# A change to a kernel

A Trainium2 kernel in raw Bass. Each change is traced through the code before it is run; then its result is given, and at the end why.

## The inputs

The reference program's inputs, by name, type and shape:

~~~text
x: float32 [128, 64, 128]
ctx_1024: float32 [128, 64, 128]
cond_1024: float32 [128, 128]
L0_xcond_Wq: float32 [128, 128]
L0_xcond_bq: float32 [128]
L0_xcond_Wkv: float32 [128, 256]
L0_xcond_bkv: float32 [256]
L0_xcond_Wp: float32 [128, 128]
L0_xcond_bp: float32 [128]
L0_xcond_Wss_q: float32 [128, 256]
L0_xcond_bss_q: float32 [256]
L0_xcond_Wss_kv: float32 [128, 256]
L0_xcond_bss_kv: float32 [256]
~~~

## The kernel

This version passes the check below. Parts that the changes do not touch are left out, as marked.

~~~python
import concourse.bass as bass
from concourse import mybir
from contextlib import ExitStack
def cross_attention_kernel(
    nc: bass.Bass,
    x: bass.AP,
    ctx_in: bass.AP,
    cond: bass.AP,
    Wq: bass.AP,
    bq: bass.AP,
    Wkv: bass.AP,
    bkv: bass.AP,
# ... lines 13 to 19 left out
):
# ... lines 21 to 25 left out
    B, L, H = x.shape
    NH = 16
    DH = H // NH
    EPS = 1e-5
    SCALE = float(DH) ** -0.5
    P = 128
    HP = NH // 2
    R = 2 * DH
    NP = 4
    GB = 2 * NP
    COLS = GB * L
    GROUPS = B // GB
    Q_TERMS = [0, 0, 0, 1, 1, 2]
    K_TERMS = [0, 1, 2, 0, 1, 0]
    TERMS = len(Q_TERMS)
    SROWS = TERMS * R
    AROWS = SROWS + 4
    NEWTON = 3
    LINKS = 4 + 3 * NEWTON
    MAGIC = 0x5F3759DF
    RING = 3
    LAG = 3
    VC = 32
    x_g = x.rearrange("(g n b) s h -> g (b s) n h", n=NP, b=2)
    c_g = ctx_in.rearrange("(g n b) s h -> g (b s) n h", n=NP, b=2)
    o_g = out.rearrange("(g n b) s h -> g (b s) n h", n=NP, b=2)
    ctx = ExitStack()
    with ctx:
# ... lines 54 to 57 left out
        wq = sb("wq", [P, H])
        wkv = sb("wkv", [P, 2 * H])
        wp = sb("wp", [P, H])
        wq_r = sb("wq_r", [P, H])
        wk_r = sb("wk_r", [P, H])
        wss = sb("wss", [P, 2, 2 * H])
        row_bss = sb("row_bss", [1, 2, 2 * H])
        row_bq = sb("row_bq", [1, H])
        row_bkv = sb("row_bkv", [1, 2 * H])
        row_bq_r = sb("row_bq_r", [1, H])
        row_bk_r = sb("row_bk_r", [1, H])
        bp_all = sb("bp_all", [P, H])
        ones_row = sb("ones_row", [1, P])
        ident = sb("ident", [P, P])
        ident_b = sb("ident_b", [P, P], bf16)
        head_ones = sb("head_ones", [2 * 64, GB, 2, L], bf16)
        cnd = sb("cnd", [P, H])
        sig = sb("sig", [P, H])
        sil = sb("sil", [P, H])
        silT = sb("silT", [P, B])
        ada = sb("ada", [P, 4, B])
        fb = sb("fb", [P, 3, B])
        X = sb("X", [P, RING, NP, H])
        C = sb("C", [P, RING, NP, H])
        XB = sb("XB", [P, RING, NP, H])
# ... lines 83 to 88 left out
        XN = sb("XN", [P, 2 * NP, H])
        xT = sb("xT", [P, COLS])
        cT = sb("cT", [P, COLS])
        qk = sb("qk", [P, 2, COLS])
        qk_res = sb("qk_res", [P, 2, COLS])
        parts = sb("parts", [P, 2, 3, COLS], bf16)
        kspread = sb("kspread", [P, 3, GB, 2, L], bf16)
        QS = [sb(f"QS{i}", [P, HP, COLS], bf16) for i in range(RING)]
        KS = [sb(f"KS{i}", [P, HP, GB, 2 * L], bf16) for i in range(RING)]
        VB = [sb(f"VB{i}", [P, GB, HP, VC]) for i in range(RING)]
        nmax = sb("nmax", [P, 2, HP, NP])
        nmax_b = sb("nmax_b", [P, 2, 2 * HP * NP], bf16)
        nmaxT = sb("nmaxT", [P, P], bf16)
        E = sb("E", [P, 2, COLS])
        U = sb("U", [P, 2, COLS])
        rden = sb("rden", [P, 2, NP * 4, 2])
        ON = sb("ON", [P, NP, 2, 4, 2, DH])
        OT = sb("OT", [P, COLS])
        Y = sb("Y", [P, NP, H])
        def bank(name):
# ... lines 109 to 116 stand in the diff
        ident_zero = sem("ident_zero")
        ident_ready = sem("ident_ready")
        ones_ready = sem("ones_ready")
        zeros_ready = sem("zeros_ready")
        kones_in = sem("kones_in")
# ... lines 122 to 124 left out
        silT_done = sem("silT_done")
        silT_ready = sem("silT_ready")
# ... lines 127 to 130 left out
        x_in, c_in, y_out, m_in = sem("x_in"), sem("c_in"), sem("y_out"), sem("m_in")
        q_in = [sem(f"q_in{i}") for i in range(3)]
        k_in = [sem(f"k_in{i}") for i in range(3)]
        bstat_ready, meanvar_ready = [sem("bstat_ready0"), sem("bstat_ready1")], sem("meanvar_ready")
        root = [sem(f"root{i}") for i in range(LINKS)]
        xn_ready, cn_ready, xb_ready = sem("xn_ready"), sem("cn_ready"), sem("xb_ready")
        s_done = [sem(f"s_done{j}") for j in range(HP)]
        max_done = [sem(f"max_done{j}") for j in range(HP)]
        nmax_hi, nmax_lo = sem("nmax_hi"), sem("nmax_lo")
        mT_done, mT_ready = sem("mT_done"), sem("mT_ready")
        xT_done, cT_done = sem("xT_done"), sem("cT_done")
        xT_ready, cT_ready = sem("xT_ready"), sem("cT_ready")
        q_done, k_done, v_done = sem("q_done"), sem("k_done"), sem("v_done")
        q_ready, k_ready, v_ready = sem("q_ready"), sem("k_ready"), sem("v_ready")
        hi_ready = [sem("q_hi"), sem("k_hi")]
        res_ready = [sem("q_res"), sem("k_res")]
        mid_ready = [sem("q_mid"), sem("k_mid")]
        lo_ready = [sem("q_lo"), sem("k_lo")]
        kspread_ready = [sem(f"kspread_ready{i}") for i in range(3)]
        st_done = [sem(f"st_done{j}") for j in range(HP)]
        exp_done = [sem(f"exp_done{j}") for j in range(HP)]
        pv_done = [sem(f"pv_done{j}") for j in range(HP)]
        u_ready = [sem("u_ready0"), sem("u_ready1")]
        ut_done = [sem("ut_done0"), sem("ut_done1")]
        rden_ready = [sem("rden_ready0"), sem("rden_ready1")]
        on_ready = [sem("on_ready0"), sem("on_ready1")]
# ... lines 157 to 171 stand in the diff
            return (t - 1, slot - LAG, 1) if slot >= LAG else (t - 2, slot - LAG + HP, 2)
        def valued(t, slot):
            return attended(t, slot - 1) if slot else (t - 2, HP - LAG - 1, 2)
        def by_batch(ap):
            return ap.rearrange("p (b s) -> p b s", b=GB)
        def per_batch(src, g):
            return src[:, bass.ds(g * GB, GB)].unsqueeze(2).to_broadcast([P, GB, L])
        def used_up(eng, i, part, t):
            if i == 0:
                eng.wait_ge(q_in[part], 16 * Q_TERMS.count(part) * (t + 1))
            else:
                eng.wait_ge(kspread_ready[part], t + 1)
        block = ctx.enter_context(nc.Block())
        @block.sync
        def _(sp):
            sp.dma_start(cnd[:, :], cond).then_inc(cond_in, 16)
            sp.dma_start(wss[:, 0, :], Wss_q).then_inc(w_in, 16)
            sp.dma_start(wss[:, 1, :], Wss_kv).then_inc(w_in, 16)
            sp.dma_start(row_bss[:, 0, :], bss_q.unsqueeze(0)).then_inc(w_in, 16)
            sp.dma_start(row_bss[:, 1, :], bss_kv.unsqueeze(0)).then_inc(w_in, 16)
            sp.dma_start(X[:, 0], x_g[0]).then_inc(x_in, 16)
            sp.dma_start(C[:, 0], c_g[0]).then_inc(c_in, 16)
            sp.dma_start(wq[:, :], Wq).then_inc(w_in, 16)
            sp.dma_start(wkv[:, :], Wkv).then_inc(w_in, 16)
            sp.dma_start(wp[:, :], Wp).then_inc(w_in, 16)
            sp.dma_start(row_bq[:, :], bq.unsqueeze(0)).then_inc(w_in, 16)
            sp.dma_start(row_bkv[:, :], bkv.unsqueeze(0)).then_inc(w_in, 16)
            sp.dma_start(bp_all[:, :], bp.partition_broadcast(P)).then_inc(w_in, 16)
            sp.wait_ge(ones_ready, 2)
            for i in range(RING):
# ... lines 202 to 225 stand in the diff
            sp.wait_ge(y_out, 16 * GROUPS)
            sp.wait_ge(kones_in, 16 * 4 * RING)
        @block.gpsimd
        def _(pool):
            nc.gpsimd.memset(ident[:, :], 0.0).then_inc(ident_zero, 1)
            nc.gpsimd.memset(ident_b[:, :], 0.0).then_inc(ident_zero, 1)
            pool.wait_ge(ident_zero, 2)
            for m in (ident, ident_b):
# ... lines 234 to 246 stand in the diff
                        nc.gpsimd.tensor_tensor(parts[:, i, 2, :], qk_res[:, i, :], parts[:, i, 1, :],
                                                ALU.subtract).then_inc(lo_ready[i], 1)
                    new = (ring + 1) % RING
                    if late:
                        pool.wait_ge(y_ready, t - 1)
                    nc.gpsimd.tensor_tensor(XB[:, new], X[:, new],
                                            bp_all[:, :].unsqueeze(1).to_broadcast([P, NP, H]),
                                            ALU.add).then_inc(xb_ready, 1)
            steps(pool, step)
        @block.scalar
        def _(act):
            act.wait_ge(cond_in, 16)
            nc.scalar.activation(sig[:, :], cnd[:, :], ACT.Exp, scale=-1.0).then_inc(cond_exp, 1)
            def normalise(g, ring, inputs, n0, ready):
                for n in range(NP):
                    ins = nc.scalar.activation(XN[:, n0 + n, :], inputs[:, ring, n, :], ACT.Identity,
                                               bias=shift[:, n0 + n:n0 + n + 1], scale=rstd[:, n0 + n:n0 + n + 1])
                ins.then_inc(ready, 1)
            def exp(g, j, prev):
                act.wait_ge(st_done[j], g + 1)
                if j >= 2:
                    act.wait_ge(pv_done[j - 2], g + 1)
                elif prev:
                    act.wait_ge(pv_done[j + 6], g)
                nc.scalar.activation(E[:, j % 2, :], T_ps[j % 2][:, :], ACT.Exp, scale=SCALE).then_inc(exp_done[j], 1)
            def unnormalised(g, half, prev):
# ... lines 273 to 289 stand in the diff
                        used_up(act, i, 0, t)
                    nc.scalar.activation(parts[:, i, 0, :], qk[:, i, :], ACT.Copy).then_inc(hi_ready[i], 1)
                def middle(i):
                    act.wait_ge(res_ready[i], t + 2)
                    if maxima:
                        used_up(act, i, 1, t)
                    nc.scalar.activation(parts[:, i, 1, :], qk_res[:, i, :], ACT.Copy).then_inc(mid_ready[i], 1)
                def exp_of_slot(slot):
# ... lines 298 to 342 stand in the diff
                            ins = nc.scalar.activation(
                                v_dst[64 * h2:64 * h2 + 64, :, b, :, h2 * DH:(h2 + 1) * DH],
# ... lines 345 to 361 stand in the diff
            nc.vector.memset(ones_row[:, :], 1.0).then_inc(ones_ready, 1)
            nc.vector.memset(head_ones[:, :, :, :].bitcast(fp32), 0.0).then_inc(cond_dve, 1)
            for v in VB:
                nc.vector.memset(v[:, :, :, :], 0.0).then_inc(cond_dve, 1)
            dve.wait_ge(cond_dve, 1 + RING)
            nc.vector.memset(head_ones[0:HP, :, 0, :], 1.0)
            nc.vector.memset(head_ones[64:64 + HP, :, 1, :], 1.0).then_inc(ones_ready, 1)
            for v in VB:
                nc.vector.memset(v[0:64, :, :, R:R + 1], 1.0)
                nc.vector.memset(v[64:128, :, :, R + 1:R + 2], 1.0).then_inc(cond_dve, 1)
            dve.wait_ge(cond_dve, 1 + 2 * RING)
            nc.vector.memset(kspread[:, :, :, :, :].bitcast(fp32), 0.0).then_inc(zeros_ready, 1)
            dve.wait_ge(w_in, 16 * N_W)
            for dst, src in ((wq_r, wq[:, :]), (wk_r, wkv[:, 0:H]), (row_bq_r, row_bq[:, :]),
                             (row_bk_r, row_bkv[:, 0:H])):
                ins = nc.vector.tensor_copy(dst[:, :].rearrange("i (r hp) -> i r hp", r=R),
                                            src.rearrange("i (hp r) -> i r hp", r=R))
            ins.then_inc(w_ready, 1)
            dve.wait_ge(cond_exp, 1)
            nc.vector.tensor_scalar(sig[:, :], sig[:, :], 1.0, None, ALU.add).then_inc(cond_dve, 1)
            dve.wait_ge(cond_dve, 2 + 2 * RING)
            nc.vector.reciprocal(sig[:, :], sig[:, :]).then_inc(cond_dve, 1)
# ... lines 384 to 396 stand in the diff
            def row_stats(g, ring, inputs, arrived, n0):
                dve.wait_ge(arrived, 16 * (g + 1))
                for n in range(NP):
                    ins = nc.vector.bn_stats(bstat[:, n0 + n, :], inputs[:, ring, n, :])
# ... lines 401 to 407 stand in the diff
                for n in range(2 * NP):
                    ins = nc.vector.bn_aggr(meanvar[:, n, :], bstat[:, n, :])
                ins.then_inc(meanvar_ready, 1)
            def root_link(g, i):
                i32 = mybir.dt.int32
                dve.wait_ge(meanvar_ready if i == 0 else root[i - 1], g + 1)
                if i == 0:
                    ins = nc.vector.tensor_scalar(var_eps[:, :], meanvar[:, :, 1], EPS, None, ALU.add)
                elif i == 1:
                    ins = nc.vector.tensor_scalar(newton[:, 0, :].bitcast(i32), var_eps[:, :].bitcast(i32), 1, None,
                                                  ALU.logical_shift_right)
                elif i == 2:
                    ins = nc.vector.tensor_scalar(rstd[:, :].bitcast(i32), newton[:, 0, :].bitcast(i32),
                                                  -1.0, float(MAGIC), ALU.mult, ALU.add)
                elif i == LINKS - 1:
                    ins = nc.vector.scalar_tensor_tensor(shift[:, :], meanvar[:, :, 0], -1.0, rstd[:, :],
                                                         ALU.mult, ALU.mult)
                elif i % 3 == 0:
                    ins = nc.vector.tensor_tensor(newton[:, 0, :], rstd[:, :], rstd[:, :], ALU.mult)
                elif i % 3 == 1:
                    ins = nc.vector.scalar_tensor_tensor(newton[:, 1, :], newton[:, 0, :], -0.5, var_eps[:, :],
                                                         ALU.mult, ALU.mult)
                else:
# ... lines 431 to 449 stand in the diff
                        dve.wait_ge(hi_ready[i], t + 1)
                        dve.wait_ge(res_ready[i], t + 1)
                    nc.vector.tensor_tensor(by_batch(qk[:, i, :]), by_batch(src[:, :]),
                                            per_batch(fb[:, i, :], t + 1), ALU.add).then_inc(ready, 1)
                def spread(part, ready):
# ... lines 455 to 460 stand in the diff
                    ins.then_inc(kspread_ready[part], 1)
                def maximum(j):
                    dve.wait_ge(s_done[j], t + 1)
                    if j == 0 and early:
                        dve.wait_ge(nmax_lo, t)
                    nc.vector.tensor_reduce(nmax[:, :, j, :].rearrange("p h n -> p n h"),
# ... lines 467 to 473 stand in the diff
                    if since(t, 3):
                        dve.wait_ge(ot_done, t - 2)
                    for h in range(2):
                        ins = nc.vector.tensor_tensor(
                            ON[:, :, half, :, h, :],
                            src[:, :, h * DH:(h + 1) * DH].rearrange("p (n j) d -> p n j d", n=NP),
# ... lines 480 to 549 stand in the diff
                        dve.wait_ge(mT_done, t)
                    flat = nmax[:, :, :, :].rearrange("p h j n -> p (h j n)")
                    nc.vector.tensor_copy(nmax_b[:, 0, :], flat).then_inc(nmax_hi, 1)
                    dve.wait_ge(nmax_hi, t + 1)
                    nc.vector.tensor_tensor(nmax_b[:, 1, :], flat, nmax_b[:, 0, :],
                                            ALU.subtract).then_inc(nmax_lo, 1)
                if late:
                    dve.wait_ge(yp_done, t - 1)
# ... lines 558 to 576 stand in the diff
            ins.then_inc(ada_done, 1)
            pe.wait_ge(ada_ready, 1)
# ... lines 579 to 585 stand in the diff
            pe.wait_ge(fb_ready, 1)
            def scores_k(g, ring, j, prev):
                if j >= 2:
                    pe.wait_ge(exp_done[j - 2], g + 1)
                elif prev:
                    pe.wait_ge(exp_done[j + 6], g)
                for b in range(GB):
                    ins = nc.tensor.matmul(T_ps[j % 2][:, b * L:(b + 1) * L], KS[ring][0:AROWS, j, b, :],
                                           QS[ring][0:AROWS, j, b * L:(b + 1) * L], start=True, stop=True)
# ... lines 595 to 608 stand in the diff
                    elif early:
                        pe.wait_ge(max_done[j + 6], t)
                    for b in range(2):
                        for n in range(NP):
                            c = (2 * n + b) * L
                            ins = nc.tensor.matmul(
                                S_ps[j % 2][64 * b:64 * b + 64, n * 2 * L:(n + 1) * 2 * L],
# ... lines 616 to 726 stand in the diff
_OUTS = [((128, 64, 128), 'float32')]
def kernel(**inputs):
# ... lines 729 to 745 left out
~~~

## The check

Each version is built for the chip and then run in the instruction-level simulator with its race detector on. The run must end, and the outputs must be finite and agree with the reference within bounds. A version can fail by a data race, a semaphore race, a deadlock, NaN or inf, wrong values, a read of memory that it has not written, or a refusal by the build. The simulator fills memory that was never written with NaN and refuses most reads of bytes that still belong to an earlier tile.

## Change 1, to the kernel above

~~~diff
--- before.py
+++ after.py
@@ -109,8 +109,10 @@
             return ctx.enter_context(nc.psum_tensor(name, [P, 512], fp32))
         S_ps = [bank("S0"), bank("S1")]
         T_ps = [bank("T0"), bank("T1")]
-        O_ps = [bank("O0"), bank("O1")]
-        M_ps = [bank("M0"), bank("M1")]
+        O_ps = bank("O")
+        A_ps = bank("bankA")
+        B_ps = bank("bankB")
+        C_ps = bank("bankC")
         w_in = sem("w_in")
         w_ready = sem("w_ready")
         cond_in = sem("cond_in")
@@ -157,15 +159,16 @@
         ot_done, ot_ready, yp_done, y_ready = sem("ot_done"), sem("ot_ready"), sem("yp_done"), sem("y_ready")
         N_W = 10
         def steps(eng, step):
-            first, last = 3, 3 + (GROUPS - 2 - 3) // RING * RING
-            for t in range(-1, first):
-                step(t, t % RING, stats=True, prep=True, maxima=t >= 0, early=t >= 1, late=t >= 2)
-            with eng.Fori(first, last, RING) as t:
+            first, last = 3, 3 + (GROUPS - 3 - 3) // RING * RING
+            for t in range(-2, first):
+                step(t, t % RING, load=True, norm=True, prep=t >= -1, maxima=t >= 0, early=t >= 1, late=t >= 2)
+            with eng.Fori(first, last - RING + 1, RING) as t:
                 for i in range(RING):
-                    step(t + i, (first + i) % RING, stats=True, prep=True, maxima=True, early=True, late=True)
+                    step(t + i, (first + i) % RING, load=True, norm=True, prep=True, maxima=True, early=True,
+                         late=True)
             for t in range(last, GROUPS + 2):
-                step(t, t % RING, stats=t + 2 < GROUPS, prep=t + 1 < GROUPS, maxima=t < GROUPS,
-                     early=t - 1 < GROUPS, late=True)
+                step(t, t % RING, load=t + 3 < GROUPS, norm=t + 2 < GROUPS, prep=t + 1 < GROUPS,
+                     maxima=t < GROUPS, early=t - 1 < GROUPS, late=True)
         def since(t, n):
             return not isinstance(t, int) or t >= n
         def attended(t, slot):
@@ -202,24 +205,35 @@
                 for r in range(4):
                     sp.dma_start(KS[i][SROWS + r:SROWS + r + 1, :, :, :],
                                  head_ones[64 * (r % 2):64 * (r % 2) + HP, :, :, :]).then_inc(kones_in, 16)
-            def step(t, ring, stats, prep, maxima, early, late):
+            def step(t, ring, load, norm, prep, maxima, early, late):
                 if since(t, 3):
                     sp.wait_ge(y_ready, t - 2)
                     sp.dma_start(o_g[t - 3], Y[:, :, :]).then_inc(y_out, 16)
-                if stats:
-                    if since(t, 1):
-                        sp.wait_ge(xb_ready, t)
-                    sp.dma_start(X[:, (ring + 2) % RING], x_g[t + 2]).then_inc(x_in, 16)
-                    sp.dma_start(C[:, (ring + 2) % RING], c_g[t + 2]).then_inc(c_in, 16)
-                if prep:
-                    if late:
-                        sp.wait_ge(st_done[HP - 1], t - 1)
+                if early:
+                    sp.wait_ge(mT_ready, t)
+                    sp.dma_start(QS[(ring - 1) % RING][SROWS:AROWS, :, :], nmaxT[:, :]).then_inc(m_in, 16)
+                def load_inputs():
+                    if since(t, 0):
+                        sp.wait_ge(xb_ready, t + 1)
+                    sp.dma_start(X[:, ring], x_g[t + 3]).then_inc(x_in, 16)
+                    sp.dma_start(C[:, ring], c_g[t + 3]).then_inc(c_in, 16)
+                if load and not prep:
+                    sp.wait_ge(bstat_ready[0], t + 3)
+                    load_inputs()
+                if prep:
                     for part in range(3):
                         sp.wait_ge(kspread_ready[part], t + 2)
                         for term in range(TERMS):
                             if K_TERMS[term] == part:
                                 sp.dma_start(KS[(ring + 1) % RING][term * R:(term + 1) * R, :, :, :],
                                              kspread[:, part, :, :, :]).then_inc(k_in[part], 16)
+                        sp.wait_ge((hi_ready, mid_ready, lo_ready)[part][0], t + 2)
+                        for term in range(TERMS):
+                            if Q_TERMS[term] == part:
+                                sp.dma_start(QS[(ring + 1) % RING][term * R:(term + 1) * R, :, :],
+                                             parts[:, 0, part, :]).then_inc(q_in[part], 16)
+                        if part == 0 and load:
+                            load_inputs()
             steps(sp, step)
             sp.wait_ge(y_ready, GROUPS)
             sp.dma_start(o_g[GROUPS - 1], Y[:, :, :]).then_inc(y_out, 16)
@@ -234,13 +248,13 @@
                 nc.gpsimd.affine_select(out=m[:, :], in_=m[:, :], compare_op=ALU.not_equal, fill=1.0, base=0,
                                         pattern=[[-1, P]], channel_multiplier=1).then_inc(ident_ready, 1)
             pool.wait_ge(w_in, 16 * N_W)
-            def step(t, ring, stats, prep, maxima, early, late):
-                if prep:
-                    for i in range(2):
+            def step(t, ring, load, norm, prep, maxima, early, late):
+                if prep:
+                    for i in (1, 0):
                         pool.wait_ge(hi_ready[i], t + 2)
                         nc.gpsimd.tensor_tensor(qk_res[:, i, :], qk[:, i, :], parts[:, i, 0, :],
                                                 ALU.subtract).then_inc(res_ready[i], 1)
-                    for i in range(2):
+                    for i in (1, 0):
                         pool.wait_ge(mid_ready[i], t + 2)
                         if maxima:
                             used_up(pool, i, 2, t)
@@ -273,17 +287,9 @@
                 act.wait_ge(pv_done[4 * half + 3], g + 1)
                 if prev:
                     act.wait_ge(ut_done[half], g)
-                nc.scalar.activation(U[:, half, :], O_ps[half][:, :], ACT.Copy).then_inc(u_ready[half], 1)
-            act.wait_ge(root[-1], 1)
-            normalise(0, 0, X, 0, xn_ready)
-            normalise(0, 0, C, NP, cn_ready)
-            def step(t, ring, stats, prep, maxima, early, late):
+                nc.scalar.activation(U[:, half, :], O_ps[:, :], ACT.Copy).then_inc(u_ready[half], 1)
+            def step(t, ring, load, norm, prep, maxima, early, late):
                 new = (ring + 1) % RING
-                def q_stack(part):
-                    for term in range(TERMS):
-                        if Q_TERMS[term] == part:
-                            act.dma_start(QS[new][term * R:(term + 1) * R, :, :],
-                                          parts[:, 0, part, :]).then_inc(q_in[part], 16)
                 def first(i):
                     act.wait_ge((q_ready, k_ready)[i], t + 2)
                     if maxima:
@@ -298,45 +304,40 @@
                     g, j, behind = attended(t, slot)
                     if early if behind == 1 else late:
                         exp(g, j, since(t, behind + 1))
+                exp_of_slot(0)
                 if early:
                     act.wait_ge(mT_done, t)
                     if late:
                         act.wait_ge(m_in, 16 * (t - 1))
-                    nc.scalar.activation(nmaxT[:, :], M_ps[1][:, 0:P // 2].bitcast(bf16),
+                    nc.scalar.activation(nmaxT[:, :], B_ps[:, 0:P // 2].bitcast(bf16),
                                          ACT.Copy).then_inc(mT_ready, 1)
-                    act.wait_ge(mT_ready, t)
-                    act.dma_start(QS[(ring - 1) % RING][SROWS:AROWS, :, :], nmaxT[:, :]).then_inc(m_in, 16)
-                exp_of_slot(0)
-                if late:
-                    unnormalised(t - 2, 0, since(t, 3))
                 exp_of_slot(1)
+                if prep:
+                    first(1)
                 exp_of_slot(2)
                 if prep:
                     first(0)
-                    if late:
-                        act.wait_ge(st_done[HP - 1], t - 1)
-                    act.wait_ge(hi_ready[0], t + 2)
-                    q_stack(0)
                 exp_of_slot(3)
-                if prep:
-                    first(1)
                 if late:
                     unnormalised(t - 2, 1, since(t, 3))
                 if prep:
+                    middle(1)
+                exp_of_slot(4)
+                if norm:
+                    act.wait_ge(root[-1], t + 3)
+                    if prep:
+                        act.wait_ge(cT_done, t + 2)
+                    normalise(t + 2, (ring + 2) % RING, C, NP, cn_ready)
+                if prep:
                     middle(0)
-                exp_of_slot(4)
-                if prep:
-                    act.wait_ge(mid_ready[0], t + 2)
-                    q_stack(1)
                 exp_of_slot(5)
                 if prep:
-                    middle(1)
                     act.wait_ge(v_done, t + 2)
                     if not maxima:
                         act.wait_ge(zeros_ready, 1)
                     if late:
                         act.wait_ge(pv_done[HP - 1], t - 1)
-                    v_src = M_ps[0][:, :].rearrange("p (n hp h2 d) -> p n hp h2 d", n=NP, hp=HP, h2=2)
+                    v_src = A_ps[:, :].rearrange("p (n hp h2 d) -> p n hp h2 d", n=NP, hp=HP, h2=2)
                     v_dst = VB[new][:, :, :, :].rearrange("p (n b) hp c -> p n b hp c", b=2)
                     for b in range(2):
                         for h2 in range(2):
@@ -345,17 +346,13 @@
                                 v_src[64 * b:64 * b + 64, :, :, h2, :], ACT.Copy)
                     ins.then_inc(v_ready, 1)
                 exp_of_slot(6)
-                if stats:
-                    act.wait_ge(root[-1], t + 3)
-                    act.wait_ge(xT_done, t + 2)
+                if norm:
+                    if prep:
+                        act.wait_ge(xT_done, t + 2)
                     normalise(t + 2, (ring + 2) % RING, X, 0, xn_ready)
                 exp_of_slot(7)
-                if prep:
-                    act.wait_ge(lo_ready[0], t + 2)
-                    q_stack(2)
-                if stats:
-                    act.wait_ge(cT_done, t + 2)
-                    normalise(t + 2, (ring + 2) % RING, C, NP, cn_ready)
+                if early:
+                    unnormalised(t - 1, 0, late)
             steps(act, step)
         @block.vector
         def _(dve):
@@ -384,13 +381,13 @@
             dve.wait_ge(cond_dve, 3 + 2 * RING)
             nc.vector.tensor_tensor(sil[:, :], cnd[:, :], sig[:, :], ALU.mult).then_inc(silu_ready, 1)
             dve.wait_ge(silT_done, 1)
-            nc.vector.tensor_copy(silT[:, :], M_ps[0][:, 0:B]).then_inc(silT_ready, 1)
+            nc.vector.tensor_copy(silT[:, :], A_ps[:, 0:B]).then_inc(silT_ready, 1)
             dve.wait_ge(ada_done, 1)
-            a4 = M_ps[1][:, :].rearrange("p (a b) -> p a b", a=4)
+            a4 = B_ps[:, :].rearrange("p (a b) -> p a b", a=4)
             nc.vector.tensor_scalar(ada[:, 0:4:2, :], a4[:, 0:4:2, :], 1.0, None, ALU.add)
             nc.vector.tensor_copy(ada[:, 1:4:2, :], a4[:, 1:4:2, :]).then_inc(ada_ready, 1)
             dve.wait_ge(fb_done, 1)
-            nc.vector.tensor_copy(fb[:, :, :], M_ps[0][:, 0:3 * B].rearrange("p (a b) -> p a b", a=3))\
+            nc.vector.tensor_copy(fb[:, :, :], A_ps[:, 0:3 * B].rearrange("p (a b) -> p a b", a=3))\
                 .then_inc(fb_ready, 1)
             dve.wait_ge(fb_ready, 1)
             dve.wait_ge(ada_ready, 1)
@@ -401,7 +398,7 @@
                 ins.then_inc(bstat_ready[n0 // NP], 1)
             def await_row_stats(g):
                 if since(g, 1):
-                    dve.wait_ge(cn_ready, g)
+                    dve.wait_ge(xn_ready, g)
                 dve.wait_ge(bstat_ready[0], g + 1)
                 dve.wait_ge(bstat_ready[1], g + 1)
             def mean_and_variance():
@@ -431,19 +428,13 @@
                     ins = nc.vector.scalar_tensor_tensor(rstd[:, :], newton[:, 1, :], 1.5, rstd[:, :],
                                                          ALU.add, ALU.mult)
                 ins.then_inc(root[i], 1)
-            row_stats(0, 0, X, x_in, 0)
-            row_stats(0, 0, C, c_in, NP)
-            await_row_stats(0)
-            mean_and_variance()
-            for i in range(LINKS):
-                root_link(0, i)
-            def step(t, ring, stats, prep, maxima, early, late):
+            def step(t, ring, load, norm, prep, maxima, early, late):
                 def scaled(src, dst, i, done, used, ready):
-                    dve.wait_ge(done, t + 2)
-                    if maxima:
-                        dve.wait_ge(used, t + 1)
+                    dve.wait_ge(done, t + 3)
+                    if prep:
+                        dve.wait_ge(used, t + 2)
                     nc.vector.tensor_tensor(by_batch(dst[:, :]), by_batch(src[:, :]),
-                                            per_batch(ada[:, i, :], t + 1), ALU.mult).then_inc(ready, 1)
+                                            per_batch(ada[:, i, :], t + 2), ALU.mult).then_inc(ready, 1)
                 def biased(src, i, done, ready):
                     dve.wait_ge(done, t + 2)
                     if maxima:
@@ -455,6 +446,8 @@
                     dve.wait_ge(ready[1], t + 2)
                     if maxima:
                         dve.wait_ge(k_in[part], 16 * K_TERMS.count(part) * (t + 1))
+                    if part == 0 and late:
+                        dve.wait_ge(st_done[HP - 1], t - 1)
                     for h2 in range(2):
                         p = slice(64 * h2, 64 * h2 + 64)
                         ins = nc.vector.tensor_copy(kspread[p, part, :, h2, :], by_batch(parts[p, 1, part, :]))
@@ -467,7 +460,7 @@
                                             S_ps[j % 2][:, :].rearrange("p (n h k) -> p n h k", n=NP, h=2),
                                             AX.X, ALU.max, negate=True).then_inc(max_done[j], 1)
                 def divide(half):
-                    src = M_ps[half][:, :].rearrange("p (n c) -> p n c", c=VC)
+                    src = (A_ps, B_ps)[half][:, :].rearrange("p (n c) -> p n c", c=VC)
                     dve.wait_ge(ut_done[half], t - 1)
                     nc.vector.reciprocal(rden[:, half], src[:, :, R:R + 2]).then_inc(rden_ready[half], 1)
                     dve.wait_ge(rden_ready[half], t - 1)
@@ -480,70 +473,58 @@
                             rden[:, half, :, h].rearrange("p (n j) -> p n j", n=NP).unsqueeze(3)
                                 .to_broadcast([P, NP, 4, DH]), ALU.mult)
                     ins.then_inc(on_ready[half], 1)
-                if prep:
-                    scaled(M_ps[0], xT, 0, xT_done, q_done, xT_ready)
-                if maxima:
-                    maximum(0)
-                if prep:
-                    scaled(M_ps[1], cT, 2, cT_done, v_done, cT_ready)
-                if maxima:
-                    maximum(1)
-                if stats:
+                def maximum_of_slot(slot):
+                    if maxima:
+                        maximum(slot)
+                def root_links(start, stop):
+                    if norm:
+                        for i in range(start, stop):
+                            root_link(t + 2, i)
+                if prep:
+                    biased(C_ps, 1, k_done, k_ready)
+                if norm:
+                    row_stats(t + 2, (ring + 2) % RING, C, c_in, NP)
+                maximum_of_slot(0)
+                if prep:
+                    biased(A_ps, 0, q_done, q_ready)
+                if norm:
                     row_stats(t + 2, (ring + 2) % RING, X, x_in, 0)
-                if prep:
-                    biased(M_ps[0], 0, q_done, q_ready)
-                if maxima:
-                    maximum(2)
-                if stats:
-                    row_stats(t + 2, (ring + 2) % RING, C, c_in, NP)
-                if prep:
-                    biased(M_ps[1], 1, k_done, k_ready)
-                if stats:
+                if norm:
                     await_row_stats(t + 2)
-                if maxima:
-                    maximum(3)
-                if stats:
+                maximum_of_slot(1)
+                if norm:
                     mean_and_variance()
-                    root_link(t + 2, 0)
+                root_links(0, 1)
+                maximum_of_slot(2)
+                if prep:
+                    spread(0, hi_ready)
+                root_links(1, 4)
                 if late:
                     divide(0)
-                if stats:
-                    root_link(t + 2, 1)
-                if prep:
-                    spread(0, hi_ready)
-                if stats:
-                    root_link(t + 2, 2)
-                if maxima:
-                    maximum(4)
-                if stats:
-                    root_link(t + 2, 3)
+                root_links(4, 7)
+                maximum_of_slot(3)
+                root_links(7, 10)
                 if late:
                     divide(1)
-                if stats:
-                    for i in range(4, 7):
-                        root_link(t + 2, i)
-                if maxima:
-                    maximum(5)
-                if stats:
-                    for i in range(7, 10):
-                        root_link(t + 2, i)
+                root_links(10, LINKS)
                 if prep:
                     spread(1, mid_ready)
-                if stats:
-                    for i in range(10, LINKS):
-                        root_link(t + 2, i)
-                if maxima:
-                    maximum(6)
+                maximum_of_slot(4)
+                if norm:
+                    scaled(C_ps, cT, 2, cT_done, v_done, cT_ready)
+                maximum_of_slot(5)
                 if late:
                     dve.wait_ge(ot_done, t - 1)
                     if since(t, 3):
                         dve.wait_ge(yp_done, t - 2)
-                    nc.vector.tensor_tensor(by_batch(OT[:, :]), by_batch(M_ps[1][:, :]),
+                    nc.vector.tensor_tensor(by_batch(OT[:, :]), by_batch(B_ps[:, :]),
                                             per_batch(fb[:, 2, :], t - 2), ALU.add).then_inc(ot_ready, 1)
-                if maxima:
-                    maximum(7)
                 if prep:
                     spread(2, lo_ready)
+                maximum_of_slot(6)
+                if norm:
+                    scaled(C_ps, xT, 0, xT_done, q_done, xT_ready)
+                maximum_of_slot(7)
                 if maxima:
                     dve.wait_ge(max_done[HP - 1], t + 1)
                     if early:
@@ -558,19 +539,19 @@
                     dve.wait_ge(xb_ready, t - 1)
                     if since(t, 3):
                         dve.wait_ge(y_out, 16 * (t - 2))
-                    nc.vector.tensor_tensor(Y[:, :, :], M_ps[0][:, :].rearrange("p (n h) -> p n h", n=NP),
+                    nc.vector.tensor_tensor(Y[:, :, :], A_ps[:, :].rearrange("p (n h) -> p n h", n=NP),
                                             XB[:, (ring - 2) % RING], ALU.add).then_inc(y_ready, 1)
             steps(dve, step)
         @block.tensor
         def _(pe):
             pe.wait_ge(ident_ready, 2)
             pe.wait_ge(silu_ready, 1)
-            nc.tensor.transpose(M_ps[0][:, 0:B], sil[:, :], ident[:, :]).then_inc(silT_done, 1)
+            nc.tensor.transpose(A_ps[:, 0:B], sil[:, :], ident[:, :]).then_inc(silT_done, 1)
             pe.wait_ge(ones_ready, 1)
             pe.wait_ge(w_in, 16 * N_W)
             pe.wait_ge(silT_ready, 1)
             for a in range(4):
-                dst = M_ps[1][:, a * B:(a + 1) * B]
+                dst = B_ps[:, a * B:(a + 1) * B]
                 cols = slice(a % 2 * H, (a % 2 + 1) * H)
                 nc.tensor.matmul(dst, wss[:, a // 2, cols], silT[:, :], start=True, stop=False)
                 ins = nc.tensor.matmul(dst, row_bss[:, a // 2, cols], ones_row[:, :], start=False, stop=True)
@@ -579,7 +560,7 @@
             pe.wait_ge(w_ready, 1)
             for a, (w, row, src) in enumerate(((wq_r[:, :], row_bq_r[:, :], 1), (wk_r[:, :], row_bk_r[:, :], 3),
                                                (wkv[:, H:2 * H], row_bkv[:, H:2 * H], 3))):
-                dst = M_ps[0][:, a * B:(a + 1) * B]
+                dst = A_ps[:, a * B:(a + 1) * B]
                 nc.tensor.matmul(dst, w, ada[:, src, :], start=True, stop=False)
                 ins = nc.tensor.matmul(dst, row, ones_row[:, :], start=False, stop=True)
             ins.then_inc(fb_done, 1)
@@ -595,14 +576,16 @@
                 ins.then_inc(st_done[j], 1)
             def values(g, ring, j, prev):
                 pe.wait_ge(exp_done[j], g + 1)
-                if prev and j % 4 == 0:
-                    pe.wait_ge(u_ready[j // 4], g)
+                if j == 4:
+                    pe.wait_ge(u_ready[0], g + 1)
+                elif prev and j == 0:
+                    pe.wait_ge(u_ready[1], g)
                 r = 32 * (j % 4)
                 for b in range(GB):
-                    ins = nc.tensor.matmul(O_ps[j // 4][r:r + VC, b * L:(b + 1) * L], VB[ring][:, b, j, :],
+                    ins = nc.tensor.matmul(O_ps[r:r + VC, b * L:(b + 1) * L], VB[ring][:, b, j, :],
                                            E[:, j % 2, b * L:(b + 1) * L], start=True, stop=True)
                 ins.then_inc(pv_done[j], 1)
-            def step(t, ring, stats, prep, maxima, early, late):
+            def step(t, ring, load, norm, prep, maxima, early, late):
                 def scores_q(j):
                     if j >= 2:
                         pe.wait_ge(max_done[j - 2], t + 1)
@@ -616,111 +599,117 @@
                                 QS[ring][0:SROWS, j, c:c + L], KS[ring][0:SROWS, j, 2 * n + b, :],
                                 start=True, stop=True)
                     ins.then_inc(s_done[j], 1)
-                def heads_of_slot(slot):
+                def attention_of_slot(slot):
+                    g, j, behind = attended(t, slot)
+                    if early if behind == 1 else late:
+                        scores_k(g, (ring - behind) % RING, j, since(t, behind + 1))
                     g, j, behind = valued(t, slot)
                     if early if behind == 1 else late:
                         values(g, (ring - behind) % RING, j, since(t, behind + 1))
+                def maxima_of_slot(slot):
                     if maxima:
                         scores_q(slot)
-                    g, j, behind = attended(t, slot)
-                    if early if behind == 1 else late:
-                        scores_k(g, (ring - behind) % RING, j, since(t, behind + 1))
-                def transposed(ps, n0, done):
+                def transposed(n0, done):
                     for n in range(NP):
-                        ins = nc.tensor.transpose(ps[:, n * P:(n + 1) * P], XN[:, n0 + n, :], ident[:, :])
+                        ins = nc.tensor.transpose(C_ps[:, n * P:(n + 1) * P], XN[:, n0 + n, :], ident[:, :])
                     ins.then_inc(done, 1)
                 def outputs_back(half):
                     pe.wait_ge(u_ready[half], t - 1)
                     for n in range(NP):
-                        ins = nc.tensor.transpose(M_ps[half][:, n * P:(n + 1) * P],
+                        ins = nc.tensor.transpose((A_ps, B_ps)[half][:, n * P:(n + 1) * P],
                                                   U[:, half, n * P:(n + 1) * P], ident[:, :])
                     ins.then_inc(ut_done[half], 1)
-                if prep:
-                    pe.wait_ge(xn_ready, t + 2)
+                attention_of_slot(0)
+                if early:
+                    pe.wait_ge(nmax_lo, t)
+                    if since(t, 3):
+                        pe.wait_ge(ot_ready, t - 2)
+                    elif late:
+                        pe.wait_ge(mT_ready, t - 1)
+                    nc.tensor.transpose(B_ps[:, 0:P // 2].bitcast(bf16),
+                                        nmax_b[:, :, :].rearrange("p a c -> p (a c)"),
+                                        ident_b[:, :]).then_inc(mT_done, 1)
+                if prep:
+                    pe.wait_ge(cT_ready, t + 2)
+                    pe.wait_ge(xT_ready, t + 2)
+                    nc.tensor.matmul(C_ps[:, :], wk_r[:, :], cT[:, :], start=True, stop=True).then_inc(k_done, 1)
+                if maxima:
+                    for part in range(3):
+                        pe.wait_ge(k_in[part], 16 * K_TERMS.count(part) * (t + 1))
+                        pe.wait_ge(q_in[part], 16 * Q_TERMS.count(part) * (t + 1))
+                maxima_of_slot(0)
+                attention_of_slot(1)
+                if prep:
+                    pe.wait_ge(xT_ready, t + 2)
                     if since(t, 3):
                         pe.wait_ge(y_ready, t - 2)
                     elif maxima:
                         pe.wait_ge(v_ready, t + 1)
-                    transposed(M_ps[0], 0, xT_done)
-                if maxima:
-                    for part in range(3):
-                        pe.wait_ge(q_in[part], 16 * Q_TERMS.count(part) * (t + 1))
-                        pe.wait_ge(k_in[part], 16 * K_TERMS.count(part) * (t + 1))
-                heads_of_slot(0)
+                    nc.tensor.matmul(A_ps[:, :], wq_r[:, :], xT[:, :], start=True, stop=True).then_inc(q_done, 1)
+                maxima_of_slot(1)
+                attention_of_slot(2)
+                maxima_of_slot(2)
                 if early:
-                    pe.wait_ge(nmax_lo, t)
-                    if since(t, 3):
-                        pe.wait_ge(ot_ready, t - 2)
-                    else:
-                        pe.wait_ge(k_ready, t + 1)
-                    nc.tensor.transpose(M_ps[1][:, 0:P // 2].bitcast(bf16),
-                                        nmax_b[:, :, :].rearrange("p a c -> p (a c)"),
-                                        ident_b[:, :]).then_inc(mT_done, 1)
-                if prep:
-                    pe.wait_ge(cn_ready, t + 2)
-                    if early:
-                        pe.wait_ge(mT_ready, t)
-                    elif maxima:
-                        pe.wait_ge(k_ready, t + 1)
-                    transposed(M_ps[1], NP, cT_done)
-                heads_of_slot(1)
-                if prep:
-                    pe.wait_ge(xT_ready, t + 2)
-                    nc.tensor.matmul(M_ps[0][:, :], wq_r[:, :], xT[:, :], start=True, stop=True).then_inc(q_done, 1)
-                heads_of_slot(2)
-                if prep:
-                    pe.wait_ge(cT_ready, t + 2)
-                    nc.tensor.matmul(M_ps[1][:, :], wk_r[:, :], cT[:, :], start=True, stop=True).then_inc(k_done, 1)
+                    pe.wait_ge(m_in, 16 * t)
+                    if not late:
+                        pe.wait_ge(kones_in, 16 * 4 * RING)
+                attention_of_slot(3)
                 if late:
                     if prep:
                         pe.wait_ge(q_ready, t + 2)
                     else:
                         pe.wait_ge(y_ready, t - 2)
                     outputs_back(0)
+                maxima_of_slot(3)
                 if early:
-                    pe.wait_ge(m_in, 16 * t)
-                    if not late:
-                        pe.wait_ge(kones_in, 16 * 4 * RING)
-                heads_of_slot(3)
-                if late:
-                    if prep:
-                        pe.wait_ge(k_ready, t + 2)
-                    elif early:
+                    pe.wait_ge(v_ready, t)
+                attention_of_slot(4)
+                if late:
+                    if early:
                         pe.wait_ge(mT_ready, t)
                     else:
                         pe.wait_ge(ot_ready, t - 2)
                     outputs_back(1)
-                if early:
-                    pe.wait_ge(v_ready, t)
-                heads_of_slot(4)
+                maxima_of_slot(4)
+                attention_of_slot(5)
                 if prep:
                     if late:
                         pe.wait_ge(on_ready[0], t - 1)
                     else:
                         pe.wait_ge(q_ready, t + 2)
-                    pe.wait_ge(cT_ready, t + 2)
                     for n in range(NP):
-                        ins = nc.tensor.matmul(M_ps[0][:, n * H:(n + 1) * H], cT[:, n * P:(n + 1) * P],
+                        ins = nc.tensor.matmul(A_ps[:, n * H:(n + 1) * H], cT[:, n * P:(n + 1) * P],
                                                wkv[:, H:2 * H], start=True, stop=True)
                     ins.then_inc(v_done, 1)
-                heads_of_slot(5)
+                if norm:
+                    pe.wait_ge(cn_ready, t + 3)
+                    if prep:
+                        pe.wait_ge(k_ready, t + 2)
+                    transposed(NP, cT_done)
+                maxima_of_slot(5)
+                attention_of_slot(6)
                 if late:
                     pe.wait_ge(on_ready[0], t - 1)
                     pe.wait_ge(on_ready[1], t - 1)
                     for n in range(NP):
-                        ins = nc.tensor.transpose(M_ps[1][:, n * P:(n + 1) * P],
+                        ins = nc.tensor.transpose(B_ps[:, n * P:(n + 1) * P],
                                                   ON[:, n].rearrange("p a j h d -> p (a j h d)"), ident[:, :])
                     ins.then_inc(ot_done, 1)
-                heads_of_slot(6)
+                maxima_of_slot(6)
+                attention_of_slot(7)
+                if norm:
+                    pe.wait_ge(xn_ready, t + 3)
+                    pe.wait_ge(cT_ready, t + 3)
+                    transposed(0, xT_done)
                 if late:
                     pe.wait_ge(ot_ready, t - 1)
                     if prep:
                         pe.wait_ge(v_ready, t + 2)
                     for n in range(NP):
-                        ins = nc.tensor.matmul(M_ps[0][:, n * H:(n + 1) * H], OT[:, n * P:(n + 1) * P],
+                        ins = nc.tensor.matmul(A_ps[:, n * H:(n + 1) * H], OT[:, n * P:(n + 1) * P],
                                                wp[:, :], start=True, stop=True)
                     ins.then_inc(yp_done, 1)
-                heads_of_slot(7)
+                maxima_of_slot(7)
             steps(pe, step)
 _INS = ['x', 'ctx_1024', 'cond_1024', 'L0_xcond_Wq', 'L0_xcond_bq', 'L0_xcond_Wkv', 'L0_xcond_bkv', 'L0_xcond_Wp',
         'L0_xcond_bp', 'L0_xcond_Wss_q', 'L0_xcond_bss_q', 'L0_xcond_Wss_kv', 'L0_xcond_bss_kv']
~~~

### Trace

1. The diff in order.
   - Banks: `O_ps` becomes one bank; `M_ps` becomes `A_ps`, `B_ps`, `C_ps`. The total stays 2+2+1+3 = 8.
   - `steps`: starts at t=-2, flags `load`/`norm` replace `stats`, the loop bound is `last - RING + 1`.
   - Sync: takes over the QS and nmaxT DMAs, loads inputs three groups ahead, loses its `st_done` wait.
   - Pool: order (1, 0).
   - Scalar: `U` half 0 copied at the end of the step, C normalised before X, prologue gone.
   - Vector: new order; `scaled` moves one step earlier and reads `C_ps`; `spread(0)` gains the `st_done` wait.
   - Tensor: `scores_k` before `values`, `scores_q` after; transposes into `C_ps` one step earlier.

2. Loop bounds. B=128 and GB=8 give GROUPS=16; `last = 3 + (16-3-3)//3*3 = 12`. The loop goes from 3 to below 10 by 3: t=3, 6, 9, covering steps 3 to 11, and the tail runs 12 to 17. The old bound 12 gave the same trips. The largest input index inside is 9+2+3=14. Last true flags: load at 12, norm 13, prep 14, maxima 15, early 16, late 17. Group 15 loads at 12, is normalised at 13, projected at 14, and its Y comes at 17.

3. Input loads. At t=-2 ring is 1; Sync waits `bstat_ready[0]` ≥ 1 and loads group 1 into slot 1. At t=-1 group 2 goes into slot 2, and at t=0 group 3 into slot 0. Can group 3 overwrite a live group 0? `sp.wait_ge(xb_ready, t + 1)` needs 1, given by Pool in step -1, and the earlier `kspread_ready[0]` wait follows k_done, which needed `cT_ready` and `xT_ready`, hence both normalisations. Could a later load's increment meet a pending `x_in` wait? The load at t comes after `kspread_ready[0]` ≥ t+2, and Vector runs `spread(0)` after both row_stats of group t+2. At t=-2 `bstat_ready[0]` belongs to X, which comes after C, so both arrival waits have passed.

4. Single `O_ps`. `valued` gives j=4..7 of group t-2 in slots 0-3 and j=0..3 of group t-1 in slots 4-7. Heads 0-3 fill all four quadrants, then Scalar ends the step with `unnormalised(t - 1, 0, late)` behind `pv_done[3]` ≥ t. The next step's j=4 waits `u_ready[0]` ≥ g+1, the count just made. For j=0 in slot 4, `u_ready[1]` ≥ t-1 is met by `unnormalised(t - 2, 1, ...)` after Scalar's slot 3. At t=1 no `prev` is needed; at t=16 the copy is of group 15; at t=17 early is false and j=4..7 of group 15 finish. `U` half 0 is rewritten only after `ut_done[0]` ≥ t-1, incremented after PE slot 3 of step t. Both sides of the bank are ordered.

5. `C_ps`. In step t: the k matmul writes, `biased` reads (`k_ready` t+2), the C transpose waits `k_ready` t+2, `scaled` reads (`cT_ready` t+3), the X transpose waits that, `scaled` reads (`xT_ready` t+3), and the next k matmul waits both counts. At t=-2 there is no k matmul, and the transposes start on an unused bank. Is cT overwritten while group t+1 still needs it? `scaled` waits `v_done` ≥ t+2, and the Trainium skill's TensorE page states that matmuls complete in program order, so the earlier k matmul is covered. xT waits `q_done` ≥ t+2.

6. `A_ps`. Order in a step: q matmul, biased, outputs_back(0), divide(0), v matmul, VB copy, yp, Y. The waits are `q_ready` t+2, `on_ready[0]` t-1, `v_ready` t+2, and next step `y_ready` t-2. For t=0..2 the q matmul waits `v_ready` t+1, and step 2's first yp is covered at t=3 by `y_ready` ≥ 1. At t=15, with prep off, `y_ready` ≥ 13 comes from step 14. Setup reads end at `fb_ready`.

7. `B_ps`. The nmax transpose at t=1 follows `ada_ready`; at t=2 it waits `mT_ready` ≥ 1; from t=3 `ot_ready` ≥ t-2. outputs_back(1) waits `mT_ready` ≥ t, or at t=17 `ot_ready` ≥ 15, which step 16 gives. The ON transpose waits both `on_ready`. Every writer follows its reader.

8. The removed Sync wait on `st_done`. QS and KS slot (t+1)%3 held group t-2, read last by scores_k j=7 in slot 2 of step t. Vector now waits `st_done[HP - 1]` ≥ t-1 before `spread(0)`, and Sync reaches QS only after `kspread_ready[0]`. Parts 1 and 2 come later in Sync's order. The nmaxT DMA waits `mT_ready` ≥ t on Sync, and PE waits `m_in` ≥ 16·t before slot 3, where j=0 of group t-1 begins. Rewriting nmaxT waits `m_in` 16·(t-1). This closes.

9. XN, rstd and shift. C is normalised first and X second, and `await_row_stats` now waits `xn_ready`, the later one, so rstd is rewritten after both readers. XN halves wait `cT_done` and `xT_done` ≥ t+2, from step t-1. At t=-2 there is no earlier reader, and `root[-1]` ≥ 1 follows both arrivals.

10. Could a step block? PE slot 0 needs `u_ready[0]` from Scalar's previous step; the k matmul needs `xT_ready` from Vector's previous step. Vector: biased k, max0, biased q, max1, max2, then `spread(0)` needs `hi_ready[1]` (Scalar after slot 1) and PE slot 2, which needs `exp_done[5]` and `exp_done[6]` from Scalar slots 0 and 1. divide(0) needs outputs_back(0), before PE's maxima 3. divide(1) needs `u_ready[1]`, made before Scalar's root wait, and PE slot 4 needs exp slot 3 and that same `u_ready[1]`. Scalar's C normalise then waits root links that follow divide(1), all fed already. `spread(1)` needs middle(1), before exp slot 4, fed by Pool's i=1 first.

11. Second half of the step. PE's C transpose waits `cn_ready`; PE slot 5 before it needs exp slot 4, ahead of that normalise. Vector's max5 follows `scaled` C, and PE's maxima 5 follows that transpose, with no back edge. `ot_done` comes after PE slot 6, needing exp slot 5. `spread(2)` needs `lo_ready[1]` from Pool. PE slot 7 needs exp slot 6, ahead of X normalise; the X transpose needs `cT_ready`, already made. yp needs `ot_ready`, before Vector's max6. The final copy needs `pv_done[3]` from PE slot 7. No cycle appears.

12. Semaphore counts. k_in and q_in for group t+1 start after `spread(0)` of step t, which follows max2, hence PE's waits for group t; Scalar's `used_up` precedes `hi_ready[0]`. `v_ready` ≥ t before slot 4 matches group t-1, copied in step t-2.

13. Weighing: operands keep legal engines and memories, and no printed old bank name remains. The riskiest access is the shared `O_ps`, closed by `pe.wait_ge(u_ready[0], g + 1)` and the j=0 wait on `u_ready[1]`. The residual risk is an overlooked ordering in the long reschedule. The forecast is a pass.

Verdict before the run: it passes the check (chance of passing: 85 in 100).

### Result

The version passed the check.

## Why change 1 passed

A near version failed with a semaphore race:

~~~text
SemaphoreRace: DVE (I-1263) waits for semaphore $118 c_in >= 32, which can be met by SP (I-79) (incremented it to 32) and also by SP (I-81) (incremented it to 48): on hardware the wait may pass after either.
~~~

From that version to this one:

~~~diff
--- before.py
+++ after.py
@@ -213,9 +213,12 @@
                     sp.wait_ge(mT_ready, t)
                     sp.dma_start(QS[(ring - 1) % RING][SROWS:AROWS, :, :], nmaxT[:, :]).then_inc(m_in, 16)
-                if load:
+                def load_inputs():
                     if since(t, 0):
                         sp.wait_ge(xb_ready, t + 1)
                     sp.dma_start(X[:, ring], x_g[t + 3]).then_inc(x_in, 16)
                     sp.dma_start(C[:, ring], c_g[t + 3]).then_inc(c_in, 16)
+                if load and not prep:
+                    sp.wait_ge(bstat_ready[0], t + 3)
+                    load_inputs()
                 if prep:
                     for part in range(3):
@@ -230,4 +233,6 @@
                                 sp.dma_start(QS[(ring + 1) % RING][term * R:(term + 1) * R, :, :],
                                              parts[:, 0, part, :]).then_inc(q_in[part], 16)
+                        if part == 0 and load:
+                            load_inputs()
             steps(sp, step)
             sp.wait_ge(y_ready, GROUPS)
~~~

The easiest break was the input prefetch, now three groups ahead. `x_in` and `c_in` are each shared by every load, so a load that is ordered after Vector's wait for the one before it, or after the increments that this wait counts, cannot help to meet that wait.

In the near version a bare `if load:` issued the loads, and `if since(t, 0)` skips the `xb_ready` wait at t=-2 and t=-1. Groups 1 and 2 were thus issued with nothing between them. `c_in` stands at 16 after group 0; SP I-79 takes it to 32 and I-81 to 48, likely the C loads of groups 1 and 2. DVE I-1263 waits for 32, the count for group 1, and either could meet it. The rule comes from the message; the Trainium skill's DMA page agrees that two DMAs in flight on one semaphore can pass a wait before the first has landed.

Here t=-2 waits `sp.wait_ge(bstat_ready[0], t + 3)`, that is 1, from X statistics that follow the C wait of group 0. From t=-1 `load_inputs()` runs after `kspread_ready[0]` ≥ t+2, and Vector reaches `spread(0, hi_ready)` only after both `row_stats` of group t+2. Group 2 therefore starts after the wait for 32 has passed.

On a chip. No chip run of this version is shown, and a pass in the simulator leaves that open.

The trace in hindsight. The forecast was right. Step 3 decided the point that the near version shows: it asked whether a later load's increment could meet a pending `x_in` wait, and closed it with `bstat_ready[0]` ≥ 1 at t=-2 and `kspread_ready[0]` ≥ t+2 afterwards. Recounted, the load of group t+3 follows Vector's wait for 16·(t+3), so it cannot help to meet it. Step 13 named the shared `O_ps` as the riskiest access instead; its waits in step 4 recount correctly. The pass settles, for the simulator, the doubts about a blocked step in steps 10 and 11. No step rested on left-out lines.

To carry over. When a change prefetches further ahead on one DMA semaphore, check at each prologue step, where guards such as `since(t, 0)` drop waits, that the next load is ordered after the consumer's wait for the previous one, or after the increments that this wait counts.
